# A change to a kernel

A Trainium2 kernel in raw Bass. Each change is traced through the code before it is run; then its result is given, and at the end why.

## The inputs

The reference program's inputs, by name, type and shape:

~~~text
x: float32 [16, 128, 256]
ctx_1024: float32 [16, 128, 256]
L0_attn_Q_w: float32 [16, 256, 64]
L0_attn_Q_b: float32 [16, 64]
L0_attn_K_w: float32 [16, 256, 64]
L0_attn_K_b: float32 [16, 64]
L0_attn_V_w: float32 [16, 256, 64]
L0_attn_V_b: float32 [16, 64]
L0_attn_O_w: float32 [16, 64, 256]
L0_attn_O_b: float32 [256]
L0_xattn_Wq: float32 [256, 1024]
L0_xattn_Wkv: float32 [256, 2048]
L0_xattn_Wout: float32 [1024, 256]
L0_xattn_bout: float32 [256]
L0_ffn_gate_w: float32 [8, 256]
L0_ffn_up_w: float32 [8, 256, 256]
L0_ffn_up_b: float32 [8, 256]
L0_ffn_down_w: float32 [8, 256, 256]
L0_ffn_down_b: float32 [8, 256]
L0_ffn_sh_up_w: float32 [256, 256]
L0_ffn_sh_up_b: float32 [256]
L0_ffn_sh_down_w: float32 [256, 256]
L0_ffn_sh_down_b: float32 [256]
~~~

## The kernel

This version passes the check below. Parts that the changes do not touch are left out, as marked.

~~~python
from contextlib import ExitStack
import concourse.bass as bass
from concourse import mybir
F32 = mybir.dt.float32
F32R = mybir.dt.float32r
U32 = mybir.dt.uint32
ALU = mybir.AluOpType
ACT = mybir.ActivationFunctionType
AX = mybir.AxisListType
P = 128
SEQS, S, D = 16, 128, 256
HEADS, DH = 16, 64
TOK = SEQS * S
KT = D // P
GROUP = 512
G = TOK // GROUP
GT = GROUP // P
QUADS = HEADS // 4
UNITS = QUADS * G
SLOTS = 2 * UNITS
SPQ = 2 * G
QW = 4 * DH
NX = 9
NE = 8
SCALE = DH ** -0.5
NEG = -1.0e30
EPS = 1e-5
INNER = HEADS * DH
IT = INNER // P
# ... lines 30 to 42 stand in the diff
            return st.enter_context(nc.sbuf_tensor(name, shape, dt))
        def sem(name):
            return st.enter_context(nc.semaphore(name))
        xt_hi = sb("xt_hi", [P, KT, TOK], F32R)
        xt_lo = sb("xt_lo", [P, KT, TOK], F32R)
        xacc = sb("xacc", [P, TOK // P, D])
        w_raw = sb("w_raw", [P, 4, KT, QW])
        w_hi = sb("w_hi", [P, 4, KT, QW], F32R)
        w_lo = sb("w_lo", [P, 4, KT, QW], F32R)
        qkv = sb("qkv", [P, 12 * GROUP])
        probs = sb("probs", [P, 2, 2, GROUP])
        probs_t = sb("probs_t", [P, 2, GROUP])
        ot_hi = sb("ot_hi", [P, 2, GROUP], F32R)
        ot_lo = sb("ot_lo", [P, 2, GROUP], F32R)
        up_hi = sb("up_hi", [P, NX, KT * D], F32R)
        up_lo = sb("up_lo", [P, NX, KT * D], F32R)
        down_hi = sb("down_hi", [P, NX, KT * D], F32R)
        down_lo = sb("down_lo", [P, NX, KT * D], F32R)
        ex_raw = sb("ex_raw", [P, 2, KT * D])
# ... lines 62 to 74 stand in the diff
        eps = sb("eps", [P, 1])
        iota8 = sb("iota8", [P, GT, NE])
        stats = sb("stats", [P, GT, 6])
# ... lines 78 to 97 left out
        comb = sb("comb", [P, GT, NX])
        comb_f = sb("comb_f", [P, GT, NX])
        comb_t = sb("comb_t", [NX, GROUP])
# ... lines 101 to 115 stand in the diff
        hid_lo = [ot_lo[:, :, :], w_lo[:, 0:2, :, :].rearrange("p a k n -> p a (k n)")]
        bank = [st.enter_context(nc.psum_tensor(f"bank{i}", [P, GROUP], F32)) for i in range(8)]
        sc_bank = bank[0:2]
        tr_bank = bank[2:4]
        pv_bank = bank[4]
        pj_bank = bank[5:7]
# ... lines 122 to 137 stand in the diff
        qk_ready, v_ready, o_added = sem("qk_ready"), sem("v_ready"), sem("o_added")
        scores, masked, exped = sem("scores"), sem("masked"), sem("exped")
        rsum_ready, probs_ready = sem("rsum_ready"), sem("probs_ready")
        transposed, pt_a, pt_b = sem("transposed"), sem("pt_a"), sem("pt_b")
# ... lines 142 to 149 stand in the diff
        comb_tp, comb_t_ready = sem("comb_tp"), sem("comb_t_ready")
        bias_done, bias_used = sem("bias_done"), sem("bias_used")
        up_done, silu_done, hid_hi_done, hid_ready = sem("up_done"), sem("silu_done"), sem("hid_hi_done"), sem("hid_ready")
        down_done, down_used, y_ready = sem("down_done"), sem("down_used"), sem("y_ready")
        block = st.enter_context(nc.Block())
        def wait_apart(eng, semaphore, value, *more):
# ... lines 156 to 163 stand in the diff
            return pe.matmul(o, a_lo, b_hi, start=False, stop=last)
        class Slot:
            def __init__(s, t, pl):
# ... lines 167 to 176 left out
                s.back = full or 1 <= p <= SLOTS
                s.evac_o = full or 2 <= p <= SLOTS + 1
                s.proj = full or p // 2 + 1 < UNITS
# ... lines 180 to 206 stand in the diff
                    src = w_quads[bass.ds(t, 1), :, part, :, :].rearrange("o p a k n -> (o p) a k n")
                    sp.dma_start(w_raw[:, part, :, :], src).then_inc(in_raw[i], 16)
                for e3 in range(EPQ):
                    e = t * EPQ + (e3 - EPQ)
                    for i in range(2):
                        src = w_experts[i, bass.ds(e, 1), :, :].rearrange("e p n -> (e p) n")
# ... lines 213 to 228 stand in the diff
            sp.wait_ge(out_done, 16 * G)
        @block.gpsimd
        def _(pool):
# ... lines 232 to 234 left out
            nc.gpsimd.affine_select(out=ident[:, :], in_=ident[:, :], compare_op=ALU.not_equal, fill=1.0, base=0,
                                    pattern=[[-1, P]], channel_multiplier=1).then_inc(consts_ready, 1)
            nc.gpsimd.affine_select(out=mask[:, :], in_=mask[:, :], compare_op=ALU.is_ge, fill=NEG, base=0,
# ... lines 238 to 260 stand in the diff
                    nc.gpsimd.tensor_tensor(hid_lo[e % 2], hid[e % 2], hid_hi[e % 2].bitcast(F32),
# ... lines 262 to 299 stand in the diff
                               xt_hi[:, k, slices(g, GROUP)], xt_lo[:, k, slices(g, GROUP)], k == 0, k == KT - 1)
                mm.then_inc(proj_qk, 1)
# ... lines 302 to 308 left out
            def project_o(half, o):
                for j in range(2):
                    tok = slices(half * 2 + j, P)
                    for k in range(KT):
# ... lines 313 to 335 stand in the diff
                            if s.static is None or s.static >= 4:
# ... lines 337 to 342 stand in the diff
                    if s.pp == 1 and f < 2 and s.proj:
                        pe.wait_ge(qk_ready, s.u(4, 4 + 3 + f))
                        if f == 0 and s.gn == 0:
                            pe.wait_ge(w_split[1], s.qn + 1)
                        project_v(f, s.gn, o)
# ... lines 348 to 353 stand in the diff
                            pe.wait_ge(ot_ready, s.u(2, 0))
                            if s.go == 0:
                                pe.wait_ge(w_split[2], s.qo + 1)
                        project_o(f - 2, o)
                def score(h):
                    if h == 0:
# ... lines 360 to 367 stand in the diff
                                       kt[s.ub][rows_h, s.pp, slices(j, P)], start=True, stop=True)
                    mm.then_inc(scores, 1)
                def turn(h):
                    pe.wait_ge(probs_ready, s.n(2, h - 1))
                    if s.static is None or s.static >= 2:
                        pe.wait_ge((pt_a, pt_b)[h], s.n(1, -1))
                    for j in range(GT):
                        mm = pe.transpose(tr_bank[h][:, slices(j, P)], probs[:, 1 - s.par, h, slices(j, P)], ident[:, :])
# ... lines 376 to 389 stand in the diff
                    pe.wait_ge(pt_b, s.n(1, 0))
                    pe.wait_ge(v_ready, s.u(2, 2 if s.pp == 1 else 0))
# ... lines 392 to 394 left out
                    for j in range(GT):
                        for h in range(2):
                            c = (1 - s.pp) * P + h * DH
                            mm = pe.matmul(pv_bank[slices(h, DH), slices(j, P)], vb[:, j, c:c + DH],
# ... lines 399 to 426 stand in the diff
                mm.then_inc(x2_tp, 1)
            def route(g):
                pe.wait_ge(x2_t_ready, g * 2 + 2)
                for j in range(GT):
                    for k in range(KT):
                        mm = pe.matmul(fr_bank[0][:, slices(j, NE)], x2_t[:, k, slices(j, P)], gate[:, k, :],
                                       start=(k == 0), stop=(k == KT - 1))
                mm.then_inc(logit_done, 1)
            def comb_turn(g):
                pe.wait_ge(comb_ready, g + 1)
                for j in range(GT):
                    mm = pe.matmul(fr_bank[1][0:NX, slices(j, P)], comb[:, j, :], ident[:, :], start=True, stop=True)
                mm.then_inc(comb_tp, 1)
            def bias(g):
                pe.wait_ge(comb_t_ready, g + 1)
                for j in range(GT):
                    mm = pe.matmul(fr_bank[j // 2][:, slices(j % 2, D)], comb_t[:, slices(j, P)], down_b[:, :],
                                   start=True, stop=True)
                    if j % 2 == 1:
                        mm.then_inc(bias_done, 1)
# ... lines 447 to 466 left out
            def down(g, e):
                pe.wait_ge(hid_ready, g * NX + (e + 1))
                for half in range(2):
# ... lines 470 to 474 left out
                    for j in (2 * half, 2 * half + 1):
                        for k in range(KT):
                            mm = three(pe, dn_bank[half][:, slices(j % 2, D)], hid_hi[e % 2][:, k, slices(j, P)],
                                       hid_lo[e % 2][:, k, slices(j, P)], down_hi[:, e, slices(k, D)],
# ... lines 479 to 523 stand in the diff
            act.wait_ge(in_cols, 16)
            for f in range(4):
                act.wait_ge(proj_qk, f + 1)
                take_qk(f, 0, 0, 0)
# ... lines 528 to 533 stand in the diff
                        wait_apart(act, proj_qk, s.u(4, 4 + f + 1))
                        take_qk(f, s.gn, s.qn, 1 - s.ub)
# ... lines 536 to 538 left out
                def exps(h):
                    for j in range(GT):
                        act.wait_ge(masked, s.n(8, 4 * h + j + 1))
                        tile = probs[:, s.par, h, slices(j, P)]
# ... lines 543 to 574 stand in the diff
                    nc.scalar.activation(x2_t[:, k, :], fr_bank[k][:, :], ACT.Copy).then_inc(x2_t_ready, 1)
            def route_exp(g):
                act.wait_ge(shift_ready, g + 1)
                nc.scalar.activation(expd[:, :, :], shifted[:, :, :], ACT.Exp).then_inc(exp_ready, 1)
            def take_comb(g):
                act.wait_ge(comb_tp, g + 1)
                nc.scalar.activation(comb_t[:, :], fr_bank[1][0:NX, :], ACT.Copy).then_inc(comb_t_ready, 1)
            def hidden(g, e):
# ... lines 583 to 590 left out
                if not (isinstance(g, int) and g == 0 and e < 2):
                    act.wait_ge(down_done, g * (2 * NX) + 2 * before)
                act.wait_ge(silu_done, g * (2 * NX) + (2 * e + 2))
                nc.scalar.activation(hid_hi[e % 2], hid[e % 2], ACT.Copy).then_inc(hid_hi_done, 1)
# ... lines 595 to 642 stand in the diff
                    for j in range(GT):
                        nc.vector.tensor_tensor_reduce(
                            probs[:, s.par, h, slices(j, P)], sc_bank[h][:, slices(j, P)], mask[:, :], -SCALE, 3.0e38,
                            ALU.add, ALU.min, negmax[:, s.par, h, j:j + 1]).then_inc(masked, 1)
                def normalise(h):
# ... lines 648 to 650 left out
                    tile = probs[:, s.par, h, :].rearrange("p (j k) -> p j k", j=GT)
                    nc.vector.tensor_tensor(tile, tile, rsum[:, h, :].unsqueeze(2).to_broadcast([P, GT, P]), ALU.mult
# ... lines 653 to 665 stand in the diff
                    dve.wait_ge(transposed, s.n(2, -1))
                    nc.vector.tensor_copy(probs_t[:, 0, :], tr_bank[0][:, :]).then_inc(pt_a, 1)
# ... lines 668 to 671 left out
                    add_o(0)
                if s.front:
# ... lines 674 to 683 stand in the diff
                    wait(dve, dve_step, s.g * s.per_body + s.c)
            ch = Chain()
# ... lines 686 to 698 left out
            def tile_of(g):
                def src(j):
# ... lines 701 to 719 stand in the diff
                apply(lambda j: x1[:, j, :], x2, mv, std, rstd).then_inc(x2_ready, 1)
            def split_x2(g):
                dve.wait_ge(x2_t_ready, g * 2 + 2)
                cols_g = bass.ds(g * GROUP, GROUP)
                ch.step(nc.vector.tensor_copy(xt_hi[:, :, cols_g], x2_t))
                nc.vector.tensor_tensor(xt_lo[:, :, cols_g], x2_t, xt_hi[:, :, cols_g].bitcast(F32), ALU.subtract
                                        ).then_inc(x2_split, 1)
# ... lines 727 to 774 left out
            def add_expert(g, e):
                for half in range(2):
                    dve.wait_ge(down_done, g * (2 * NX) + (2 * e + half + 1))
                    if e > 0:
                        dve.wait_ge(down_used, g * (2 * NX) + (2 * e - 1 + half))
                    for j in (2 * half, 2 * half + 1):
                        last = nc.vector.scalar_tensor_tensor(
                            out=yacc[:, j, :], in0=dn_bank[half][:, slices(j % 2, D)], scalar=comb_f[:, j, e:e + 1],
                            in1=yacc[:, j, :], op0=ALU.mult, op1=ALU.add)
                    last.then_inc(down_used, 1)
            def finish(g):
# ... lines 786 to 788 left out
                if not (isinstance(g, int) and g == 0):
                    dve.wait_ge(out_done, g * 16)
# ... lines 791 to 813 stand in the diff
                ffn_and_front(g, True)
            ffn_and_front(G - 1, False)
def kernel(**inputs):
# ... lines 817 to 819 left out
    a = {k: np.asarray(v) for k, v in inputs.items()}
    def heads_in(w):
# ... lines 822 to 827 stand in the diff
    def by_partition(w):
# ... lines 829 to 845 stand in the diff
    nc = bacc.Bacc("TRN2", target_bir_lowering=False, num_devices=1)
    aps = {k: nc.dram_tensor(f"in_{k}", v.shape, F32, kind="ExternalInput").ap() for k, v in arrays.items()}
    out = nc.dram_tensor("out_0", (TOK, D), F32, kind="ExternalOutput").ap()
    decoder_program(nc, out=out, **aps)
    r = run_bass_kernel_spmd(nc, [{f"in_{k}": v for k, v in arrays.items()}], core_ids=[0])
    return r.results[0]["out_0"].reshape(SEQS, S, D)
~~~

## The check

Each version is built for the chip and then run in the instruction-level simulator with its race detector on. The run must end, and the outputs must be finite and agree with the reference within bounds. A version can fail by a data race, a semaphore race, a deadlock, NaN or inf, wrong values, a read of memory that it has not written, or a refusal by the build. The simulator fills memory that was never written with NaN and refuses most reads of bytes that still belong to an earlier tile.

## Change 1, to the kernel above

~~~diff
--- before.py
+++ after.py
@@ -30,13 +30,14 @@
 Q, K, V, O = range(4)
 PARTS = (slice(Q, V), slice(V, O), slice(O, O + 1))
 EPQ = NX // (QUADS - 1)
-X2_TURN = 4
-FRONT_STEPS = 27
-BODY_STEPS = 23
+LAG = 2
+CROSS, X2_TURN, ROUTE = 2, 5, 6
+FRONT_STEPS = 25
+BODY_STEPS = 22
 def slices(i, n):
     return slice(i * n, (i + 1) * n)
-def decoder_program(nc, x, ctx_in, w_quads, w_o, w_v, w_out, w_experts, w_gate, col_bias, row_bias,
-                    down_bias, out):
+def decoder_program(nc, x, x_t, ctx_t_in, w_quads, w_cross, w_experts, w_gate, col_bias, row_bias, down_bias,
+                    out):
     st = ExitStack()
     with st:
         def sb(name, shape, dt=F32):
@@ -62,13 +63,10 @@
         wvo = sb("wvo", [P, KT, D])
         gate = sb("gate", [P, KT, NE])
         cols = sb("cols", [P, 2 * IT + IT + 2 * NX])
-        rows = sb("rows", [1, 2 * D])
-        brow = sb("brow", [1, 2 * D])
         bcast = sb("bcast", [P, 2 * D])
         down_b = sb("down_b", [NX, D])
         ident = sb("ident", [P, P])
         mask = sb("mask", [P, P])
-        ones = sb("ones", [1, P])
         negmax = sb("negmax", [P, 2, 2, GT])
         sums = sb("sums", [P, 2, 2, GT])
         rsum = sb("rsum", [P, 2, GT])
@@ -101,15 +99,14 @@
         qt = [qkv[:, (2 * b) * GROUP:(2 * b + 2) * GROUP].rearrange("p (a n) -> p a n", a=2) for b in range(2)]
         kt = [qkv[:, (4 + 2 * b) * GROUP:(6 + 2 * b) * GROUP].rearrange("p (a n) -> p a n", a=2) for b in range(2)]
         vv = [qkv[:, (8 + 2 * b) * GROUP:(10 + 2 * b) * GROUP].rearrange("p (t n) -> p t n", t=GT) for b in range(2)]
-        wv_raw = qkv[:, 0:4 * GROUP].rearrange("p (k n) -> p k n", k=KT)
-        wv_t = qkv[:, 4 * GROUP:8 * GROUP].rearrange("p (i n) -> p i n", i=IT)
-        wout_raw = qkv[:, 8 * GROUP:12 * GROUP].rearrange("p (i n) -> p i n", i=IT)
-        wo_all = probs[:, :, :, :].rearrange("p a b n -> p (a b n)").rearrange("p (i n) -> p i n", i=IT)
-        def tile4(i):
-            return qkv[:, 2 * i * GROUP:2 * (i + 1) * GROUP].rearrange("p (t n) -> p t n", t=GT)
-        ctx_n, x1, x2, yacc = tile4(0), tile4(1), tile4(2), tile4(3)
-        ctx_t = qkv[:, 8 * GROUP:10 * GROUP].rearrange("p (k n) -> p k n", k=KT)
-        x2_t = qkv[:, 10 * GROUP:12 * GROUP].rearrange("p (k n) -> p k n", k=KT)
+        xt_raw = [xacc[:, slices(b, GT), :].rearrange("p t n -> p (t n)").rearrange("p (k n) -> p k n", k=KT)
+                  for b in range(G)]
+        w_flat = w_raw[:, :, :, :].rearrange("p a k n -> p (a k n)")
+        x1 = w_flat[:, 0:2 * GROUP].rearrange("p (t n) -> p t n", t=GT)
+        ctx_t = w_flat[:, 2 * GROUP:4 * GROUP].rearrange("p (k n) -> p k n", k=KT)
+        x2 = qkv[:, 0:2 * GROUP].rearrange("p (t n) -> p t n", t=GT)
+        x2_t = qkv[:, 4 * GROUP:6 * GROUP].rearrange("p (k n) -> p k n", k=KT)
+        yacc = qkv[:, 2 * GROUP:4 * GROUP].rearrange("p (t n) -> p t n", t=GT)
         hid = [probs[:, b, :, :] for b in range(2)]
         yout = probs_t[:, :, :].rearrange("p a n -> p (a n)").rearrange("p (t n) -> p t n", t=GT)
         hid_hi = [ot_hi[:, :, :], w_hi[:, 0:2, :, :].rearrange("p a k n -> p a (k n)")]
@@ -122,16 +119,17 @@
         up_bank = [bank[0:2], bank[2:4]]
         dn_bank = bank[4:6]
         fr_bank = bank[6:8]
+        in_xt = [sem(f"in_xt{b}") for b in range(G)]
         in_x = [sem(f"in_x{b}") for b in range(G)]
-        in_quad = sem("in_quad")
-        in_wo, in_cols, in_cross, in_small = sem("in_wo"), sem("in_cols"), sem("in_cross"), sem("in_small")
+        in_quad = [sem("in_quad_qk"), sem("in_quad_v"), sem("in_quad_o")]
+        in_cols, in_bcast, in_small, in_cross = sem("in_cols"), sem("in_bcast"), sem("in_small"), sem("in_cross")
         in_raw = [sem("in_raw_qk"), sem("in_raw_v"), sem("in_raw_o")]
         in_ex = [sem("in_up"), sem("in_down")]
         in_ctx, out_done = sem("in_ctx"), sem("out_done")
         consts_ready = sem("consts_ready")
         pool_step, pool_half = sem("pool_step"), sem("pool_half")
-        xt_psum, xt_hi_ready, xt_ready = sem("xt_psum"), sem("xt_hi_ready"), sem("xt_ready")
-        setup_pe, setup_act, setup_dve = sem("setup_pe"), sem("setup_act"), sem("setup_dve")
+        xt_hi_ready, xt_ready, x_ready = sem("xt_hi_ready"), sem("xt_ready"), sem("x_ready")
+        wvo_step, wvo_ready = sem("wvo_step"), sem("wvo_ready")
         w_split = [sem("w_split_qk"), sem("w_split_v"), sem("w_split_o")]
         ex_split = [sem("up_split"), sem("down_split")]
         proj_qk, proj_v, proj_o = sem("proj_qk"), sem("proj_v"), sem("proj_o")
@@ -142,8 +140,7 @@
         pv_done, ot_hi_ready, ot_ready = sem("pv_done"), sem("ot_hi_ready"), sem("ot_ready")
         var_ready, std_ready, dve_step = sem("var_ready"), sem("std_ready"), sem("dve_step")
         var3_ready, std3_ready = sem("var3_ready"), sem("std3_ready")
-        ctx_tp, ctx_t_ready, cross_done, cross_used = (sem("ctx_tp"), sem("ctx_t_ready"), sem("cross_done"),
-                                                       sem("cross_used"))
+        cross_done, cross_used = sem("cross_done"), sem("cross_used")
         x2_ready, x2_tp, x2_t_ready, x2_split = sem("x2_ready"), sem("x2_tp"), sem("x2_t_ready"), sem("x2_split")
         logit_done, shift_ready, exp_ready, comb_ready = (sem("logit_done"), sem("shift_ready"),
                                                           sem("exp_ready"), sem("comb_ready"))
@@ -156,8 +153,12 @@
             pairs = [(semaphore, value), *zip(more[::2], more[1::2])]
             pairs = [(s, v if isinstance(v, int) else eng.to_reg(v)) for s, v in pairs]
             eng.wait_ge(consts_ready, 3)
+            if eng is nc.scalar:
+                eng.wait_ge(in_cols, 16)
             for s, v in pairs:
                 eng.wait_ge(s, v)
+        def v_bias(s):
+            return cols[:, bass.ds(s.qo2 * 2 + (2 * IT + s.pp), 1)]
         def three(pe, o, a_hi, a_lo, b_hi, b_lo, first, last):
             pe.matmul(o, a_hi, b_hi, start=first, stop=False)
             pe.matmul(o, a_hi, b_lo, start=False, stop=False)
@@ -180,27 +181,42 @@
                 s.oproj = s.pp == 1 and (full or p >= 3)
                 s.gn = (pl // 2 + 1) % G
                 s.qn = t + (pl // 2 + 1) // G
+                s.qo2 = t + (pl // 2 - 1) // G
                 s.go = (pl // 2 - 1) % G
                 s.qo = t + (pl // 2 - 1) // G
             def n(s, per_slot, c):
                 return s.t * (SPQ * per_slot) + (s.pl * per_slot + c)
             def u(s, per_unit, c):
                 return s.t * (G * per_unit) + (s.pl // 2 * per_unit + c)
-        def all_slots(eng, emit):
+        def all_slots(eng, emit, behind={}):
             for p in range(3):
                 emit(Slot(0, p))
+                behind.get(p, lambda: None)()
             with eng.Fori(0, QUADS - 1) as t:
                 for pl in range(3, 3 + SPQ):
                     emit(Slot(t, pl))
             for pl in range(3, SPQ + 2):
                 emit(Slot(QUADS - 1, pl))
+                behind.get((QUADS - 1) * SPQ + pl, lambda: None)()
         @block.sync
         def _(sp):
+            def load_xt(b):
+                src = x_t[:, slices(b, GROUP)].rearrange("(k p) n -> p k n", p=P)
+                sp.dma_start(xt_raw[b], src).then_inc(in_xt[b], 16)
+            load_xt(0)
+            for i, part in enumerate(PARTS):
+                sp.dma_start(w_raw[:, part, :, :], w_quads[0, :, part, :, :]).then_inc(in_quad[i], 16)
+                if i < 2:
+                    load_xt(i + 1)
+            load_xt(3)
             for b in range(G):
+                if b > 0:
+                    sp.wait_ge(wvo_step, b)
+                sp.dma_start(ex_raw[:, :, :], w_cross[b]).then_inc(in_cross, 16)
+                sp.wait_ge(xt_ready, b + 1)
                 sp.dma_start(xacc[:, slices(b, GT), :], x[slices(b, GROUP), :].rearrange("(t p) d -> p t d", p=P)
                              ).then_inc(in_x[b], 16)
-                if b == 0:
-                    sp.dma_start(w_raw[:, :, :, :], w_quads[0]).then_inc(in_quad, 16)
+            sp.wait_ge(wvo_step, G)
             with sp.Fori(1, QUADS) as t:
                 for i, part in enumerate(PARTS):
                     sp.wait_ge(w_split[i], t)
@@ -213,16 +229,17 @@
                         sp.dma_start(ex_raw[:, i, :], src).then_inc(in_ex[i], 16)
                     wait_apart(sp, ex_split[0], e + 1, ex_split[1], e + 1)
             def load_ctx(g):
-                src = ctx_in[bass.ds(g * GROUP, GROUP), :].rearrange("(t p) d -> p t d", p=P)
-                sp.dma_start(ctx_n, src).then_inc(in_ctx, 16)
+                src = ctx_t_in[:, bass.ds(g * GROUP, GROUP)].rearrange("(k p) n -> p k n", p=P)
+                sp.dma_start(ctx_t, src).then_inc(in_ctx, 16)
             def store(g):
                 sp.wait_ge(y_ready, g + 1)
                 dst = out[bass.ds(g * GROUP, GROUP), :].rearrange("(t p) d -> p t d", p=P)
                 sp.dma_start(dst, yout).then_inc(out_done, 16)
-            sp.wait_ge(scores, 2 * SLOTS)
+            for i in range(3):
+                sp.wait_ge(w_split[i], QUADS)
             load_ctx(0)
             with sp.Fori(0, G - 1) as g:
-                sp.wait_ge(ctx_tp, g + 1)
+                sp.wait_ge(cross_done, g * 2 + 2)
                 load_ctx(g + 1)
                 store(g)
             store(G - 1)
@@ -238,23 +255,33 @@
                                     pattern=[[-1, P]], channel_multiplier=1).then_inc(consts_ready, 1)
             nc.gpsimd.iota(iota8[:, :, :], pattern=[[0, GT], [1, NE]], base=0, channel_multiplier=0,
                            allow_small_or_imprecise_dtypes=True).then_inc(consts_ready, 1)
+            pool.wait_ge(in_bcast, 16)
+            for b in range(G):
+                tile = xacc[:, slices(b, GT), :]
+                pool.wait_ge(in_x[b], 16)
+                nc.gpsimd.tensor_tensor(tile, tile, bcast[:, 0:D].unsqueeze(1).to_broadcast([P, GT, D]), ALU.add
+                                        ).then_inc(x_ready, 1)
             def split(hi, lo, raw, half, done):
                 nc.gpsimd.tensor_copy(hi, raw).then_inc(half, 1)
                 pool.wait_ge(half, done[1])
                 nc.gpsimd.tensor_tensor(lo, raw, hi.bitcast(F32), ALU.subtract).then_inc(done[0], 1)
             steps_per_quad = len(PARTS) + 2 * EPQ
+            def split_part(t, i, step):
+                wait_apart(pool, in_raw[i], t * 16, (proj_qk, proj_v, proj_o)[i], t * (G * (4, 2, 2)[i]))
+                part = PARTS[i]
+                split(w_hi[:, part, :, :], w_lo[:, part, :, :], w_raw[:, part, :, :], pool_half,
+                      (w_split[i], (t - 1) * steps_per_quad + step))
             with pool.Fori(1, QUADS) as t:
-                for i, part in enumerate(PARTS):
-                    wait_apart(pool, in_raw[i], t * 16, (proj_qk, proj_v, proj_o)[i], t * (G * (4, 2, 2)[i]))
-                    split(w_hi[:, part, :, :], w_lo[:, part, :, :], w_raw[:, part, :, :], pool_half,
-                          (w_split[i], t * steps_per_quad + (i + 1 - steps_per_quad)))
+                split_part(t, 0, 1)
+                split_part(t, 1, 2)
                 for e3 in range(EPQ):
                     for i, (hi, lo) in enumerate(((up_hi, up_lo), (down_hi, down_lo))):
                         e = t * EPQ + (e3 - EPQ)
                         wait_apart(pool, in_ex[i], e * 16 + 16)
                         split(hi[:, bass.ds(e, 1), :].rearrange("p e n -> p (e n)"),
                               lo[:, bass.ds(e, 1), :].rearrange("p e n -> p (e n)"), ex_raw[:, i, :], pool_half,
-                              (ex_split[i], t * steps_per_quad + (len(PARTS) + 2 * e3 + i + 1 - steps_per_quad)))
+                              (ex_split[i], (t - 1) * steps_per_quad + (2 * e3 + i + 3)))
+                split_part(t, 2, steps_per_quad)
             with pool.Fori(0, G) as g:
                 for e in range(NX):
                     pool.wait_ge(hid_hi_done, g * NX + (e + 1))
@@ -262,38 +289,6 @@
                                             ALU.subtract).then_inc(hid_ready, 1)
         @block.tensor
         def _(pe):
-            pe.wait_ge(consts_ready, 1)
-            for b in range(G):
-                pe.wait_ge(in_x[b], 16)
-                for k in range(KT):
-                    for j in range(GT):
-                        mm = pe.transpose(bank[b * KT + k][:, slices(j, P)], xacc[:, b * GT + j, slices(k, P)],
-                                          ident[:, :])
-                    mm.then_inc(xt_psum, 1)
-            pe.wait_ge(in_cross, 32)
-            for f in range(IT // 2):
-                pe.wait_ge(xt_ready, f + 1)
-                for i in range(2 * f, 2 * f + 2):
-                    for k in range(KT):
-                        mm = pe.transpose(bank[f][:, (i % 2) * D + k * P:(i % 2) * D + (k + 1) * P],
-                                          wv_raw[:, k, slices(i, P)], ident[:, :])
-                mm.then_inc(setup_pe, 1)
-            pe.wait_ge(in_cols, 16)
-            pe.wait_ge(in_wo, 16)
-            pe.wait_ge(xt_ready, 5)
-            for i in range(IT):
-                mm = pe.matmul(bank[4][0:1, 0:D], cols[:, 2 * IT + i:2 * IT + i + 1], wo_all[:, i, :],
-                               start=(i == 0), stop=(i == IT - 1))
-            mm.then_inc(setup_pe, 1)
-            pe.wait_ge(setup_act, IT // 2)
-            pe.wait_ge(xt_ready, 7)
-            for m in range(KT):
-                for i in range(IT):
-                    mm = pe.matmul(bank[6][:, slices(m, D)], wv_t[:, i, slices(m, P)], wout_raw[:, i, :],
-                                   start=(i == 0), stop=(i == IT - 1))
-            mm.then_inc(setup_pe, 1)
-            pe.wait_ge(setup_dve, 2)
-            pe.matmul(bank[5][:, :], ones[0:1, :], brow[0:1, :], start=True, stop=True).then_inc(setup_pe, 1)
             def project_qk(part, pair, g, o):
                 for k in range(KT):
                     mm = three(pe, o, w_hi[:, part, k, slices(pair, P)], w_lo[:, part, k, slices(pair, P)],
@@ -313,23 +308,28 @@
                         mm = three(pe, o[:, slices(j, D)], ot_hi[:, k, tok], ot_lo[:, k, tok],
                                    w_hi[:, O, k, :], w_lo[:, O, k, :], k == 0, k == KT - 1)
                 mm.then_inc(proj_o, 1)
-            pe.wait_ge(xt_ready, G * KT)
+            pe.wait_ge(xt_ready, 1)
             pe.wait_ge(w_split[0], 1)
             for f in range(4):
-                if f == 0:
-                    pe.wait_ge(setup_dve, 3)
-                elif f == 1:
-                    pe.wait_ge(setup_act, IT // 2 + 1)
-                else:
+                if f >= 2:
                     pe.wait_ge(qk_ready, f - 1)
                 project_qk((Q, K)[f // 2], f % 2, 0, pj_bank[f % 2][:, :])
             for f in range(2):
                 pe.wait_ge(qk_ready, 3 + f)
                 pe.wait_ge(w_split[1], 1)
                 project_v(f, 0, pj_bank[f][:, :])
+            pe.wait_ge(consts_ready, 3)
+            def cross_weights(r):
+                pe.wait_ge(in_cross, 16 * (r + 1))
+                for i in range(2):
+                    for m in range(KT):
+                        mm = pe.matmul(bank[7][:, slices(m, D)], ex_raw[:, 0, i * D + m * P:i * D + (m + 1) * P],
+                                       ex_raw[:, 1, slices(i, D)], start=(r == 0 and i == 0 and m == 0),
+                                       stop=(r == G - 1 and i == 1), skip_group_check=True)
+                mm.then_inc(wvo_step, 1)
             def slot(s):
                 def fill(f):
-                    o = pj_bank[f % 2][:, :]
+                    o = pj_bank[0 if s.static == SLOTS + 1 else f % 2][:, :]
                     if s.pp == 0 and s.proj:
                         if f < 2:
                             pe.wait_ge(v_ready, s.u(2, f + 1))
@@ -337,6 +337,8 @@
                                 pe.wait_ge(o_added, s.u(2, f - 3))
                         else:
                             pe.wait_ge(qk_ready, s.u(4, 4 + f - 1))
+                        if f == 0 and s.static is not None and s.gn > 0:
+                            pe.wait_ge(xt_ready, s.gn + 1)
                         if f == 0 and s.gn == 0:
                             pe.wait_ge(w_split[0], s.qn + 1)
                         project_qk((Q, K)[f // 2], f % 2, s.gn, o)
@@ -348,6 +350,8 @@
                     if s.oproj and f >= 2:
                         if s.proj:
                             pe.wait_ge(v_ready, s.u(2, 2 + f - 1))
+                        elif s.static == SLOTS + 1 and f == 3:
+                            pe.wait_ge(o_added, s.u(2, -1))
                         else:
                             pe.wait_ge(o_added, s.u(2, f - 1 - 4))
                         if f == 2:
@@ -360,8 +364,6 @@
                         pe.wait_ge(qk_ready, s.u(4, 4))
                     if s.first > 0 or s.static is None:
                         pe.wait_ge(masked, s.n(8, -4 + 4 * h))
-                    elif h == 0:
-                        pe.wait_ge(setup_act, IT // 2)
                     for j in range(GT):
                         rows_h = slices(h, DH)
                         mm = pe.matmul(sc_bank[h][:, slices(j, P)], qt[s.ub][rows_h, s.pp, slices(j, P)],
@@ -376,14 +378,14 @@
                     mm.then_inc(transposed, 1)
                 if s.front:
                     score(0)
+                if s.back:
+                    turn(0)
                 fill(0)
                 if s.back:
-                    turn(0)
+                    turn(1)
                 if s.front:
                     score(1)
                 fill(1)
-                if s.back:
-                    turn(1)
                 fill(2)
                 if s.back:
                     pe.wait_ge(pt_a, s.n(1, 0))
@@ -399,28 +401,26 @@
                                            probs_t[:, h, slices(j, P)], start=True, stop=True)
                     mm.then_inc(pv_done, 1)
                 fill(3)
-            all_slots(pe, slot)
-            def ctx_turn(g):
-                pe.wait_ge(in_ctx, g * 16 + 16)
+            def cross(g, half):
+                if half == 0:
+                    pe.wait_ge(in_ctx, g * 16 + 16)
+                    pe.wait_ge(wvo_ready, 1)
                 if isinstance(g, int) and g == 0:
-                    pe.wait_ge(o_added, 2 * UNITS)
+                    o = fr_bank[1]
+                    if half == 1:
+                        pe.wait_ge(cross_used, 1)
                 else:
+                    o = fr_bank[half]
                     pe.wait_ge(bias_used, g * 2)
-                for k in range(KT):
-                    for j in range(GT):
-                        mm = pe.transpose(fr_bank[k][:, slices(j, P)], ctx_n[:, j, slices(k, P)], ident[:, :])
-                mm.then_inc(ctx_tp, 1)
-            def cross(g):
-                pe.wait_ge(setup_act, IT // 2 + 1)
-                pe.wait_ge(ctx_t_ready, g * 2 + 2)
-                for j in range(GT):
+                for j in range(2):
                     for k in range(KT):
-                        mm = pe.matmul(fr_bank[j // 2][:, slices(j % 2, D)], ctx_t[:, k, slices(j, P)], wvo[:, k, :],
+                        mm = pe.matmul(o[:, slices(j, D)], ctx_t[:, k, slices(2 * half + j, P)], wvo[:, k, :],
                                        start=(k == 0), stop=(k == KT - 1))
-                    if j % 2 == 1:
-                        mm.then_inc(cross_done, 1)
+                mm.then_inc(cross_done, 1)
             def x2_turn(g):
                 pe.wait_ge(x2_ready, g + 1)
+                if isinstance(g, int) and g == 0:
+                    pe.wait_ge(o_added, 2 * UNITS - 2)
                 for k in range(KT):
                     for j in range(GT):
                         mm = pe.transpose(fr_bank[k][:, slices(j, P)], x2[:, j, slices(k, P)], ident[:, :])
@@ -479,45 +479,48 @@
                                        down_lo[:, e, slices(k, D)], k == 0, k == KT - 1)
                     mm.then_inc(down_done, 1)
             def ffn_and_front(g, front):
-                bias(g)
-                up(g, 0)
-                for e in range(1, NX):
-                    if front and e - 1 in front_pe:
-                        front_pe[e - 1](g + 1)
-                    up(g, e)
-                    down(g, e - 1)
-                down(g, NX - 1)
-            front_pe = {0: ctx_turn, 1: cross, X2_TURN: x2_turn, X2_TURN + 1: route, X2_TURN + 3: comb_turn}
-            for step in front_pe.values():
-                step(0)
+                for e in range(NX + LAG):
+                    if e < NX:
+                        up(g, e)
+                    if e == 1:
+                        comb_turn(g)
+                    if e == 2:
+                        bias(g)
+                    if e >= LAG:
+                        down(g, e - LAG)
+                    if front and e == CROSS:
+                        cross(g + 1, 0)
+                        cross(g + 1, 1)
+                    if front and e == X2_TURN:
+                        x2_turn(g + 1)
+                    if front and e == ROUTE:
+                        route(g + 1)
+            all_slots(pe, slot, {0: lambda: cross_weights(0), 1: lambda: cross_weights(1),
+                                 2: lambda: (cross_weights(2), cross_weights(3)),
+                                 27: lambda: cross(0, 0), 29: lambda: cross(0, 1), 31: lambda: x2_turn(0),
+                                 32: lambda: route(0)})
             ffn_and_front(0, True)
             with pe.Fori(1, G - 1) as g:
                 ffn_and_front(g, True)
             ffn_and_front(G - 1, False)
         @block.scalar
         def _(act):
-            act.dma_start(wo_all, w_o.rearrange("(i p) n -> p i n", p=P)).then_inc(in_wo, 16)
             act.dma_start(cols[:, :], col_bias).then_inc(in_cols, 16)
-            act.dma_start(wv_raw, w_v.rearrange("(k p) n -> p k n", p=P)).then_inc(in_cross, 16)
-            act.dma_start(wout_raw, w_out.rearrange("(i p) n -> p i n", p=P)).then_inc(in_cross, 16)
-            act.dma_start(rows[:, :], row_bias).then_inc(in_small, 16)
+            act.dma_start(bcast[:, :], row_bias.partition_broadcast(P)).then_inc(in_bcast, 16)
             act.dma_start(down_b[:, :], down_bias).then_inc(in_small, 16)
             act.dma_start(gate[:, :, :], w_gate).then_inc(in_small, 16)
-            for f in range(G * KT):
-                act.wait_ge(xt_psum, f + 1)
-                nc.scalar.activation(xt_hi[:, f % KT, slices(f // KT, GROUP)], bank[f][:, :], ACT.Copy
-                                     ).then_inc(xt_hi_ready, 1)
-            for f in range(IT // 2):
-                act.wait_ge(setup_pe, f + 1)
-                nc.scalar.activation(wv_t[:, 2 * f:2 * f + 2, :], bank[f][:, :].rearrange("p (i n) -> p i n", i=2),
-                                     ACT.Copy).then_inc(setup_act, 1)
-            act.wait_ge(setup_pe, IT // 2 + 2)
-            nc.scalar.activation(wvo[:, :, :], bank[6][:, :].rearrange("p (k n) -> p k n", k=KT), ACT.Copy
-                                 ).then_inc(setup_act, 1)
+            def split_xt(b):
+                act.wait_ge(in_xt[b], 16)
+                nc.scalar.activation(xt_hi[:, :, slices(b, GROUP)], xt_raw[b], ACT.Copy).then_inc(xt_hi_ready, 1)
+            split_xt(0)
             def take_qk(f, g, quad, ub):
                 dst = (qt, kt)[f // 2][ub][:, f % 2, :]
                 b = cols[:, bass.ds(quad * 2 + ((f // 2) * IT + f % 2), 1)]
                 nc.scalar.activation(dst, pj_bank[f % 2][:, :], ACT.Identity, bias=b).then_inc(qk_ready, 1)
+            def take_wvo():
+                act.wait_ge(wvo_step, G)
+                nc.scalar.activation(wvo[:, :, :], bank[7][:, :].rearrange("p (k n) -> p k n", k=KT), ACT.Copy
+                                     ).then_inc(wvo_ready, 1)
             def take_v(f, ub):
                 nc.scalar.activation(vv[ub][:, 2 * f:2 * f + 2, :],
                                      pj_bank[f][:, :].rearrange("p (j n) -> p j n", j=2), ACT.Copy).then_inc(v_ready, 1)
@@ -528,6 +531,8 @@
             for f in range(2):
                 act.wait_ge(proj_v, f + 1)
                 take_v(f, 0)
+            for b in range(1, G):
+                split_xt(b)
             def slot(s):
                 def take(f):
                     if s.pp == 0 and s.proj:
@@ -543,32 +548,29 @@
                         nc.scalar.activation(tile, tile, ACT.Exp, scale=-1.0, bias=negmax[:, s.par, h, j:j + 1],
                                              accum_out=sums[:, s.par, h, j:j + 1]).then_inc(exped, 1)
                 if s.evac_o:
-                    act.wait_ge(pv_done, s.n(1, -1))
+                    waits = (pv_done, s.n(1, -1))
                     if s.pp == 0 and (s.static is None or s.static >= 4):
-                        act.wait_ge(proj_o, s.u(2, -2))
-                    nc.scalar.activation(ot_hi[:, s.pp, :], pv_bank[:, :], ACT.Copy).then_inc(ot_hi_ready, 1)
+                        waits += (proj_o, s.u(2, -2))
+                    wait_apart(act, *waits)
+                    nc.scalar.activation(ot_hi[:, s.pp, :], pv_bank[:, :], ACT.Identity, bias=v_bias(s)
+                                         ).then_inc(ot_hi_ready, 1)
                 if s.front:
                     exps(0)
                 take(0)
+                if s.back:
+                    act.wait_ge(transposed, s.n(2, 0))
+                    nc.scalar.activation(probs_t[:, 1, :], tr_bank[1][:, :], ACT.Copy).then_inc(pt_b, 1)
                 if s.front:
                     exps(1)
                 take(1)
-                if s.back:
-                    act.wait_ge(transposed, s.n(2, 0))
-                    nc.scalar.activation(probs_t[:, 1, :], tr_bank[1][:, :], ACT.Copy).then_inc(pt_b, 1)
                 take(2)
                 take(3)
-            all_slots(act, slot)
             def root1(g):
                 act.wait_ge(var_ready, g * 2 + 1)
                 nc.scalar.activation(std[:, :], mv[:, :, 1], ACT.Sqrt, bias=eps[:, 0:1]).then_inc(std_ready, 1)
             def root2(g):
                 act.wait_ge(var_ready, g * 2 + 2)
                 nc.scalar.activation(std[:, :], mv[:, :, 1], ACT.Sqrt, bias=eps[:, 0:1]).then_inc(std_ready, 1)
-            def take_ctx(g):
-                act.wait_ge(ctx_tp, g + 1)
-                for k in range(KT):
-                    nc.scalar.activation(ctx_t[:, k, :], fr_bank[k][:, :], ACT.Copy).then_inc(ctx_t_ready, 1)
             def take_x2(g):
                 act.wait_ge(x2_tp, g + 1)
                 for k in range(KT):
@@ -595,48 +597,48 @@
             def ffn_and_front(g, front):
                 for e in range(NX):
                     hidden(g, e)
-                    if front:
-                        for step in front_act.get(e, ()):
-                            step(g + 1)
+                    if e == 1:
+                        take_comb(g)
+                    if front and e == 2:
+                        root1(g + 1)
+                    if front and e == CROSS + 1:
+                        root2(g + 1)
+                    if front and e == X2_TURN:
+                        take_x2(g + 1)
+                    if front and e == ROUTE:
+                        route_exp(g + 1)
                 act.wait_ge(var3_ready, g + 1)
                 nc.scalar.activation(std3[:, :], mv3[:, :, 1], ACT.Sqrt, bias=eps[:, 0:1]).then_inc(std3_ready, 1)
-            front_act = {0: (root1, take_ctx), 2: (root2,), X2_TURN: (take_x2,), X2_TURN + 1: (route_exp,),
-                         X2_TURN + 3: (take_comb,)}
-            for steps in front_act.values():
-                for step in steps:
-                    step(0)
+            all_slots(act, slot, {2: take_wvo, 27: lambda: root1(0), 30: lambda: root2(0), 31: lambda: take_x2(0),
+                                  33: lambda: route_exp(0)})
             ffn_and_front(0, True)
             with act.Fori(1, G - 1) as g:
                 ffn_and_front(g, True)
             ffn_and_front(G - 1, False)
         @block.vector
         def _(dve):
-            nc.vector.memset(ones[:, :], 1.0).then_inc(dve_step, 1)
             nc.vector.memset(eps[:, :], EPS).then_inc(dve_step, 1)
             nc.vector.memset(comb[:, :, :], 1.0).then_inc(dve_step, 1)
-            dve.wait_ge(in_quad, 16)
-            for i, part in enumerate(PARTS):
+            def split_xt(b):
+                dve.wait_ge(xt_hi_ready, b + 1)
+                hi = xt_hi[:, :, slices(b, GROUP)]
+                nc.vector.tensor_tensor(xt_lo[:, :, slices(b, GROUP)], xt_raw[b], hi.bitcast(F32),
+                                        ALU.subtract).then_inc(xt_ready, 1)
+            def split_part(i):
+                part = PARTS[i]
+                dve.wait_ge(in_quad[i], 16)
                 nc.vector.tensor_copy(w_hi[:, part, :, :], w_raw[:, part, :, :]).then_inc(dve_step, 1)
-                dve.wait_ge(dve_step, 4 + i)
+                dve.wait_ge(dve_step, 3 + i)
                 nc.vector.tensor_tensor(w_lo[:, part, :, :], w_raw[:, part, :, :], w_hi[:, part, :, :].bitcast(F32),
                                         ALU.subtract).then_inc(w_split[i], 1)
-            for f in range(G * KT):
-                dve.wait_ge(xt_hi_ready, f + 1)
-                hi = xt_hi[:, f % KT, slices(f // KT, GROUP)]
-                nc.vector.tensor_tensor(xt_lo[:, f % KT, slices(f // KT, GROUP)], bank[f][:, :], hi.bitcast(F32),
-                                        ALU.subtract).then_inc(xt_ready, 1)
-            dve.wait_ge(in_small, 48)
-            dve.wait_ge(setup_pe, IT // 2 + 1)
-            nc.vector.tensor_tensor(brow[:, 0:D], bank[4][0:1, 0:D], rows[:, 0:D], ALU.add).then_inc(setup_dve, 1)
-            nc.vector.tensor_copy(brow[:, D:2 * D], rows[:, D:2 * D]).then_inc(setup_dve, 1)
-            dve.wait_ge(setup_pe, IT // 2 + 3)
-            nc.vector.tensor_copy(bcast[:, :], bank[5][:, :]).then_inc(setup_dve, 1)
-            dve.wait_ge(setup_dve, 3)
-            nc.vector.tensor_tensor(xacc[:, :, :], xacc[:, :, :],
-                                    bcast[:, 0:D].unsqueeze(1).to_broadcast([P, TOK // P, D]), ALU.add
-                                    ).then_inc(setup_dve, 1)
+            split_xt(0)
+            split_part(0)
+            split_part(1)
+            split_xt(1)
+            split_part(2)
+            split_xt(2)
+            split_xt(3)
             dve.wait_ge(consts_ready, 3)
-            dve.wait_ge(setup_dve, 4)
             def slot(s):
                 def mask_and_max(h):
                     wait_apart(dve, scores, s.n(2, h + 1))
@@ -653,13 +655,17 @@
                                             ).then_inc(probs_ready, 1)
                 def add_o(half):
                     dve.wait_ge(proj_o, s.u(2, half - 1))
+                    if half == 0 and s.static is None:
+                        dve.wait_ge(x_ready, s.go + 1)
+                    o = pj_bank[0 if s.static == SLOTS + 1 else half]
                     tile = xacc[:, s.go * GT + 2 * half:s.go * GT + 2 * half + 2, :]
-                    nc.vector.tensor_tensor(tile, pj_bank[half][:, :].rearrange("p (j n) -> p j n", j=2), tile,
+                    nc.vector.tensor_tensor(tile, o[:, :].rearrange("p (j n) -> p j n", j=2), tile,
                                             ALU.add).then_inc(o_added, 1)
                 if s.evac_o:
                     dve.wait_ge(ot_hi_ready, s.n(1, -1))
-                    nc.vector.tensor_tensor(ot_lo[:, s.pp, :], pv_bank[:, :], ot_hi[:, s.pp, :].bitcast(F32),
-                                            ALU.subtract).then_inc(ot_ready, 1)
+                    nc.vector.scalar_tensor_tensor(out=ot_lo[:, s.pp, :], in0=pv_bank[:, :], scalar=v_bias(s),
+                                                   in1=ot_hi[:, s.pp, :].bitcast(F32), op0=ALU.add,
+                                                   op1=ALU.subtract).then_inc(ot_ready, 1)
                 if s.front:
                     mask_and_max(0)
                 if s.back:
@@ -674,10 +680,9 @@
                     normalise(1)
                 if s.oproj:
                     add_o(1)
-            all_slots(dve, slot)
             class Chain:
                 per_body = BODY_STEPS
-                c, g = 6, 0
+                c, g = 5, 0
                 def step(s, ins, wait=lambda eng, semaphore, value: eng.wait_ge(semaphore, value)):
                     s.c += 1
                     ins.then_inc(dve_step, 1)
@@ -701,19 +706,22 @@
                     return xacc[:, bass.ds(g * GT + j, 1), :].rearrange("p t n -> p (t n)")
                 return src
             def norm1_stats(g):
+                if isinstance(g, int) and g == 0:
+                    dve.wait_ge(o_added, 2 * (UNITS - G + 1))
                 statistics(tile_of(g), stats, mv, var_ready)
             def norm1(g):
                 dve.wait_ge(std_ready, g * 2 + 1)
                 ch.step(apply(tile_of(g), x1, mv, std, rstd))
                 ch.step(nc.vector.tensor_tensor(x1, x1, bcast[:, D:2 * D].unsqueeze(1).to_broadcast([P, GT, D]),
                                                 ALU.add))
-            def add_cross(g):
-                for half in range(2):
-                    dve.wait_ge(cross_done, g * 2 + (half + 1))
-                    tile = x1[:, 2 * half:2 * half + 2, :]
-                    last = nc.vector.tensor_tensor(tile, fr_bank[half][:, :].rearrange("p (j n) -> p j n", j=2), tile,
-                                                   ALU.add)
-                ch.step(last)
+            def add_cross(g, half):
+                dve.wait_ge(cross_done, g * 2 + (half + 1))
+                tile = x1[:, 2 * half:2 * half + 2, :]
+                o = fr_bank[1 if isinstance(g, int) and g == 0 else half]
+                nc.vector.tensor_tensor(tile, o[:, :].rearrange("p (j n) -> p j n", j=2), tile, ALU.add
+                                        ).then_inc(cross_used, 1)
+            def norm2_stats(g):
+                dve.wait_ge(cross_used, g * 2 + 2)
                 statistics(lambda j: x1[:, j, :], stats, mv, var_ready)
             def norm2(g):
                 dve.wait_ge(std_ready, g * 2 + 2)
@@ -791,23 +799,34 @@
                 apply(lambda j: yacc[:, j, :], yout, mv3, std3, rstd3).then_inc(y_ready, 1)
             def ffn_and_front(g, front):
                 ch.g, ch.c = g, FRONT_STEPS
+                if front:
+                    norm1_stats(g + 1)
                 start_y(g)
-                for e in range(NX):
-                    if front:
-                        for step in front_dve.get(e, ()):
-                            step(g + 1)
-                    add_expert(g, e)
+                if front:
+                    norm1(g + 1)
+                for e in range(LAG, NX + LAG):
+                    add_expert(g, e - LAG)
+                    if front and e == CROSS:
+                        add_cross(g + 1, 0)
+                        add_cross(g + 1, 1)
+                        norm2_stats(g + 1)
+                    if front and e == CROSS + 1:
+                        norm2(g + 1)
+                    if front and e == X2_TURN:
+                        split_x2(g + 1)
+                    if front and e == ROUTE:
+                        best_two(g + 1)
+                    if front and e == ROUTE + 1:
+                        weigh(g + 1)
                 finish(g)
                 if front:
-                    ch.per_body == ch.c - FRONT_STEPS or fail(ch.c - FRONT_STEPS)
+                    ch.c - FRONT_STEPS == BODY_STEPS or fail(ch.c - FRONT_STEPS)
             def fail(n):
                 raise ValueError(f"{n} steps of VectorE per group")
-            front_dve = {0: (norm1_stats, norm1), 1: (add_cross, norm2), X2_TURN + 1: (split_x2,),
-                         X2_TURN + 2: (best_two,), X2_TURN + 3: (weigh,)}
+            all_slots(dve, slot, {27: lambda: norm1_stats(0), 28: lambda: (norm1(0), add_cross(0, 0)),
+                                  30: lambda: (add_cross(0, 1), norm2_stats(0)), 31: lambda: norm2(0), 32: lambda: split_x2(0),
+                                  33: lambda: (best_two(0), weigh(0))})
             dve.wait_ge(o_added, 2 * UNITS)
-            for steps in front_dve.values():
-                for step in steps:
-                    step(0)
             ch.c == FRONT_STEPS or fail(ch.c)
             ffn_and_front(0, True)
             with dve.Fori(1, G - 1) as g:
@@ -822,6 +841,8 @@
         return w.reshape(QUADS, 4, KT, P, DH).transpose(0, 3, 2, 1, 4).reshape(QUADS, P, KT, QW)
     w_o = a["L0_attn_O_w"].reshape(INNER, D)
     o_quads = w_o.reshape(QUADS, KT, P, D).transpose(0, 2, 1, 3)
+    w_v_t = a["L0_xattn_Wkv"][:, INNER:].T
+    w_out = a["L0_xattn_Wout"]
     up = np.concatenate([a["L0_ffn_up_w"], a["L0_ffn_sh_up_w"][None]])
     down = np.concatenate([a["L0_ffn_down_w"], a["L0_ffn_sh_down_w"][None]])
     up_b = np.concatenate([a["L0_ffn_up_b"], a["L0_ffn_sh_up_b"][None]])
@@ -829,17 +850,17 @@
         return w.reshape(NX, KT, P, D).transpose(0, 2, 1, 3).reshape(NX, P, KT * D)
     arrays = {
         "x": a["x"].reshape(TOK, D),
-        "ctx_in": a["ctx_1024"].reshape(TOK, D),
+        "x_t": a["x"].reshape(TOK, D).T,
+        "ctx_t_in": a["ctx_1024"].reshape(TOK, D).T,
         "w_quads": np.stack([heads_in(a["L0_attn_Q_w"]), heads_in(a["L0_attn_K_w"]), heads_in(a["L0_attn_V_w"]),
                              o_quads], axis=2),
-        "w_o": w_o,
-        "w_v": a["L0_xattn_Wkv"][:, INNER:],
-        "w_out": a["L0_xattn_Wout"],
+        "w_cross": np.concatenate([w_v_t.reshape(4, 1, 2, P, D), w_out.reshape(4, 1, 2, P, D)], axis=1
+                                  ).transpose(0, 3, 1, 2, 4).reshape(4, P, 2, 2 * D),
         "w_experts": np.stack([by_partition(up), by_partition(down)]),
         "w_gate": a["L0_ffn_gate_w"].T.reshape(KT, P, NE).transpose(1, 0, 2),
         "col_bias": np.concatenate([a[f"L0_attn_{n}_b"].reshape(IT, P).T for n in "QKV"]
                                    + [up_b.reshape(2 * NX, P).T], axis=1),
-        "row_bias": np.concatenate([a["L0_attn_O_b"], a["L0_xattn_bout"]])[None],
+        "row_bias": np.concatenate([a["L0_attn_O_b"], a["L0_xattn_bout"]]),
         "down_bias": np.concatenate([a["L0_ffn_down_b"], a["L0_ffn_sh_down_b"][None]]),
     }
     arrays = {k: np.ascontiguousarray(v) for k, v in arrays.items()}
~~~

### Trace

**Step 1. Hunks in order.**
- Constants: `LAG`, `CROSS`, `ROUTE`, step counts.
- Buffers: `rows`, `brow`, `ones` go. `xt_raw` aliases `xacc`; `x1` and `ctx_t` alias `w_raw`; `x2`, `yacc`, `x2_t` alias `qkv`.
- Semaphores: `in_xt`, per-part `in_quad`, `in_bcast`, `x_ready`, `wvo_step`, `wvo_ready` arrive; the setup ones go.
- `wait_apart` on ScalarE also waits `in_cols`; `v_bias` is new.
- SP: x_t, cross-weight and x loads; transposed context loads.
- GpSimd: adds the O bias to `xacc`; part O is split last.
- TensorE: setup transposes go, `cross_weights` uses bank 7, turns move, the group-0 front runs behind slots 27 to 32.
- ScalarE: loads `bcast`, `down_b`, `gate`; splits x; adds the V bias.
- VectorE: setup goes, new split order, front behind slots 27 to 33.
- Host: layouts.

**Step 2. Can the `xacc` alias be overwritten early?** ScalarE copies `xt_raw[b]` into `xt_hi` and increments `xt_hi_ready`. VectorE waits for b+1, subtracts and increments `xt_ready`. SP does `sp.wait_ge(xt_ready, b + 1)` before loading x over it, so both readers are finished. GpSimd waits `in_x[b]`, and `add_o` in the loop waits `x_ready >= s.go + 1`. Slots 3, 5, 7, 9 have go 0, 1, 2, 3, so every group is covered on the first trip.

**Step 3. Is group 3 of xt ready at slot 4?** That slot is in the loop, so the `xt_ready` wait is skipped. VectorE finishes `split_xt(3)` before its slot 0, and TensorE at slot 1 waits `masked`, incremented by later VectorE work on a strict FIFO queue. Ordered.

**Step 4. Counts.** `dve_step`: two memsets, then copies 3, 4, 5 match `3 + i`, and the chain starts at 5. `pool_half`: 1, 2, then 3 to 8, then 9, with `steps_per_quad` = 9. `w_split` reaches 4 = `QUADS` from one VectorE and three GpSimd increments.

**Step 5. Does `cross_weights` accumulate properly?** Only r=0, i=0, m=0 has `start`. The Trainium skill's PSUM page says that start clears the written bits of the whole bank on the written quadrants, so the first m=1 matmul overwrites its own columns and later ones add. Bank 7 is outside the score, transpose, pv and pj banks (0 to 6). `ex_raw` is reloaded only after `wvo_step >= b`; `in_cross` reaches 16(r+1) one load at a time. The host layout gives Wv transposed as stationary and Wout as moving: correct.

**Step 6. Can setup deadlock?** x load 3 needs `wvo_step` 3, which follows TensorE slot 2. Slots 0 to 2 need VectorE's splits and, from GpSimd, only the constants, and GpSimd issues those before its x adds. `split_part(1, 2)` waits `proj_o` 8, met at slot 9; slot 11 is the first to need that split. SP needs it only at t=2, after the experts of t=1. No cycle.

**Step 7. Is the V bias column right?** At slot 10 (t=0, pl=10), evacuation serves slot 8: quad 1, pp 0. `qo2` = 0 + (5-1)//4 = 1, column 16+2+0 = 18. Right. VectorE reads `cols` after `ot_hi_ready`, whose ScalarE producer waited `in_cols`. `scalar_tensor_tensor` has one PSUM tensor, one SBUF tensor and a `[P,1]` scalar, all from partition 0.

**Step 8. The moved turns.** In slot p, `turn(0)` needs `probs_ready` 2p-1 and `turn(1)` needs 2p, both from slot p-1. ScalarE's `take(0)` needs `fill(0)`, which precedes `turn(1)`, so its wait on `transposed` 2p is reachable. pv still follows both copies. Closed.

**Step 9. Front aliases and banks.** `x2` is qt[0], `x2_t` is kt[0]; unit 14 last uses them at slots 28 and 29, and the writes follow slot 31. `x1` covers raw Q and K, whose last splits precede slot 28's work. `ctx_t` waits for all three `w_split`. `cross(0, ...)` uses bank 7 after `wvo_ready`, and half 1 waits `cross_used` 1. `x2_turn(0)` uses bank 6 after `o_added` 30; slot 33 uses only pj bank 0, with its second half waiting `o_added` 31. `norm1_stats(0)` waits 26, covering unit 12 through slot 27.

**Step 10. Each removed wait: who now waits for the small loads?** VectorE loses `dve.wait_ge(in_small, 48)`. ScalarE still issues

`act.dma_start(down_b[:, :], down_bias).then_inc(in_small, 16)`
`act.dma_start(gate[:, :, :], w_gate).then_inc(in_small, 16)`

The `in_bcast` wait replaces only the row-bias share. No printed line of the new version waits on `in_small`.

Is `gate` ordered another way? `route(0)` on TensorE begins with `pe.wait_ge(x2_t_ready, g * 2 + 2)` and reads `gate[:, k, :]` at once. `x2_t_ready` comes from ScalarE copies. ScalarE issued the gate DMA earlier, but issue is not completion; the skill's DMA page says the full completion increment is what shows that data landed. The waited loads `in_cols` and `in_bcast` are other DMAs, issued before it on the same queue, and their completion does not show that of `gate`. The chain back from `x2_t_ready` through `x2_tp`, `x2_ready`, `std_ready`, `cross_done` and `o_added` shows no wait on gate's completion.

`bias(0)` is the same: it waits only `comb_t_ready` and reads `down_b[:, :]`.

**Step 11. Could a left-out line hold the wait?** Those lines are unchanged. A surviving wait for 48 would now hang, since only 32 arrives; a smaller one would have duplicated the removed wait. `route` and `bias` are printed in full and hold none. The printed code leaves both reads unordered.

**Step 12. Remaining.** `comb_turn` then `bias` on bank 7 is ordered by `comb_t_ready`. The first `down` into bank 5 follows `comb_ready`, hence VectorE's last `add_o`. `cross(g+1)` waits `bias_used` (g+1)*2. No further fault found.

**Step 13. Weighing.** The loads are issued at kernel start and `route(0)` comes after slot 32, so the data would almost surely have landed and the values would be right. The missing order exists on every schedule, and the race detector judges order rather than luck. The forecast is a data race on `gate` between its DMA write and TensorE's read in `route(0)`, with `down_b` next.

Verdict before the run: it fails with a data race (chance of passing: 9 in 100).

### Result

The version failed with a data race.

~~~text
RaceCondition: Single-core race (core 0)
READ(gate) without proper synchronization with prior op WRITE(gate) that updates in_small to 32, but this READ only waited on in_small >= 0. The prior op is SDMA packets on HWDGE queue of Activation (qActDynamicHW) engines 0,1,2,3,4,5,6,7,8,9,10,11,12,13,14,15 (#3 on engine 0).
Prior Instruction I-3049 : ACT DMACopy out=[dt.float32@gate_set:[[16, 128], [1, 16]]] in=[dt.float32@in_w_gate_set:[[16, 128], [1, 16]]] queue=qActDynamicHW mode=Copy oob_is_err=True cce_op=AluOpType.bypass single_packet=False ant_dge_precooked=True  update:S[in_small]+=16
Current Instruction I-1741 :  PE Matmult wait:S[x2_t_ready]>=2 out=[dt.float32@bank6_set:[[512, 128], [1, 8]]] in=[dt.float32@gate_set:[[16, 128], [1, 8]], dt.float32@qkv_set+2048:[[6144, 128], [1, 128]]] start_tensor_calc=True stop_tensor_calc=False tile_size=(128, 128) tile_position=(0, 0) 
~~~

## Trying a fix

Step 10 found this fault. The message's WRITE(gate), raising `in_small` to 32, is the gate DMA; I-1741 is the first matmul of `route(0)`, into bank6, with `in_small >= 0`. One TensorE wait for 32 before the slots also covers `down_b` in `bias`.

~~~diff
--- before.py
+++ after.py
@@ -320,4 +320,5 @@
                 project_v(f, 0, pj_bank[f][:, :])
             pe.wait_ge(consts_ready, 3)
+            pe.wait_ge(in_small, 32)
             def cross_weights(r):
                 pe.wait_ge(in_cross, 16 * (r + 1))
~~~

Both small loads add 16 each, and ScalarE issues them before any wait, so 32 is always reached and no cycle arises. TensorE alone reads `gate` and `down_b` in printed lines, all later in its stream. `bcast` reaches VectorE through `x_ready`. The remaining risk is a second fault hidden behind this race in the reordered expert phase, whose waits are partly left out; the printed order there looks closed. Chance of passing: 78 in 100.

The patched version passed the check.

The pass confirms that TensorE's wait for 32 orders the reported `gate` read; `down_b` is covered by the same count. It cures the fault, though the patched version was not run on a chip. It adds a little more order than needed: TensorE's slots now start only after both loads, while the first reader is `route(0)`, behind slot 32. A wait just before `route(0)` would also precede `bias(0)`.

## Why change 1 failed

The rule is from the DMA page of the Trainium skill: only the full completion increment shows that data landed; issuing early, or on the same queue behind awaited loads, does not. Before the change, VectorE waited for 48 before its `setup_dve` steps, and TensorE did `pe.wait_ge(setup_dve, 2)` before its slots. A chip has the same missing order; stale bytes are unlikely in time (not run), but nothing forbids them.

The trace in hindsight. The forecast of the trace was right. Step 10 decided it, by asking who waits for `in_small` once the VectorE wait is gone. Step 11 reasoned about left-out lines; the message settles that no wait covers the reported read. The message does not name the second exposed read, `down_b` in `bias(0)`, and no run tested it alone. The pass of the patched version also bears out, for the simulator, the findings of steps 6 and 9 on deadlock and aliases.

To carry over. When a setup block is removed, list each wait in it and every buffer those semaphores covered, then find a completion wait on the path to each remaining reader; an early DMA issue is not one.
